# A change to a kernel

A Trainium2 kernel in Tile. Each change is traced through the code before it is run; then its result is given, and at the end why.

## The inputs

The reference program's inputs, by name, type and shape:

~~~text
x: float32 [32, 128, 128]
ctx_1024: float32 [32, 128, 128]
L0_attn_qn_w: float32 [128]
L0_attn_qn_b: float32 [128]
L0_attn_q_w: float32 [128, 128]
L0_attn_q_b: float32 [128]
L0_attn_kvn_w: float32 [128]
L0_attn_kvn_b: float32 [128]
L0_attn_kv_w: float32 [128, 256]
L0_attn_kv_b: float32 [256]
L0_attn_out_w: float32 [128, 128]
L0_attn_out_b: float32 [128]
L0_attn_ln_w: float32 [8]
L0_attn_ln_b: float32 [8]
L0_attn_rh_w: float32 [128, 1]
L0_attn_rh_b: float32 [1]
L0_xattn_w_kv: float32 [128, 2048]
L0_xattn_w_q: float32 [128, 1024]
L0_xattn_w_out1: float32 [1024, 128]
L0_xattn_w_out2: float32 [128, 128]
L0_xattn_gamma: float32 [128]
L0_ffn_router_weight: float32 [16, 128]
L0_ffn_e_bias: float32 [16]
L0_ffn_gate_w: float32 [16, 64, 128]
L0_ffn_up_w: float32 [16, 64, 128]
L0_ffn_down_w: float32 [16, 128, 64]
L0_ffn_sh_gate_w: float32 [128, 128]
L0_ffn_sh_up_w: float32 [128, 128]
L0_ffn_sh_down_w: float32 [128, 128]
L1_attn_w_qkv: float32 [384, 128]
L1_attn_w_out: float32 [128, 128]
L1_attn_sorf_signs: float32 [16, 4, 3, 64]
L1_attn_sorf_scales: float32 [16, 4, 64]
L1_xattn_w_q: float32 [128, 128]
L1_xattn_b_q: float32 [128]
L1_xattn_w_k: float32 [128, 128]
L1_xattn_b_k: float32 [128]
L1_xattn_w_v: float32 [128, 128]
L1_xattn_b_v: float32 [128]
L1_xattn_w_o: float32 [128, 128]
L1_xattn_b_o: float32 [128]
L1_ffn_gate_w: float32 [16, 128]
L1_ffn_expert_bias: float32 [16]
L1_ffn_w1: float32 [16, 128, 128]
L1_ffn_w2: float32 [16, 128, 128]
L1_ffn_w3: float32 [16, 128, 128]
L1_ffn_sw1: float32 [128, 128]
L1_ffn_sw2: float32 [128, 128]
L1_ffn_sw3: float32 [128, 128]
~~~

## The kernel

This version passes the check below. Parts that the changes do not touch are left out, as marked.

~~~python
from contextlib import ExitStack
import numpy as np
import concourse.bass as bass
import concourse.tile as tile
from concourse import mybir
from concourse._compat import with_exitstack
F32 = mybir.dt.float32
I32 = mybir.dt.int32
AF = mybir.ActivationFunctionType
ALU = mybir.AluOpType
AX = mybir.AxisListType
B, S, D = 32, 128, 128
T = B * S
GB = 4
GT = GB * S
NG = T // GT
NH, HD = 16, 8
XC, XD = 8, 64
E = 16
BIG = 1e30
def _constants():
# ... lines 22 to 28 left out
    head = (p[:, None] // HD) == np.arange(NH)[None, :]
# ... lines 30 to 44 left out
    scale = np.power(f4(10.0), np.linspace(0.0, mel, 4, dtype=f4) / f4(2595.0)) - f4(1.0)
# ... lines 46 to 58 left out
def _layout(i):
    col = lambda v: np.asarray(v).reshape(128, 1)
    rows = lambda v, n: np.broadcast_to(np.asarray(v).reshape(1, -1), (128, n))
# ... lines 62 to 68 left out
    pad = lambda a: np.concatenate([a, np.zeros((128 - len(a), a.shape[1]), a.dtype)], 0)
    return {
        "par": {
# ... lines 72 to 78 left out
            "out_b": col(i["L0_attn_out_b"]),
            "ln_w": col(np.tile(i["L0_attn_ln_w"], NH)),
            "ln_b": col(np.tile(i["L0_attn_ln_b"], NH)),
            "rh_w": col(i["L0_attn_rh_w"]),
            "rh_b": rows(i["L0_attn_rh_b"], 1),
            "gamma": col(i["L0_xattn_gamma"]),
            "e_bias": rows(i["L0_ffn_e_bias"], E),
            "s1": col(signs[:, 0, 0, :HD]),
            "s2": pad(signs[:, 0, 1, :].T),
            "s3": pad(signs[:, 0, 2, :].T),
            "g": pad(scales[:, 0, :32].T),
            "b_q": col(i["L1_xattn_b_q"]),
            "b_k": col(i["L1_xattn_b_k"]),
# ... lines 92 to 98 stand in the diff
            "k": kvw[:, :128],
            "ks": _swap(kvw[:, :128]),
            "v": kvw[:, 128:],
            "o": i["L0_attn_out_w"],
        },
        "w0x": {
# ... lines 105 to 107 left out
            "o1": chunks(i["L0_xattn_w_out1"]),
            "o2": i["L0_xattn_w_out2"],
        },
        "w0f": {
            "r": i["L0_ffn_router_weight"].T,
            "g": i["L0_ffn_gate_w"].reshape(1024, 128).T,
            "u": i["L0_ffn_up_w"].reshape(1024, 128).T,
            "d": chunks(i["L0_ffn_down_w"].transpose(0, 2, 1).reshape(1024, 128)),
            "sg": i["L0_ffn_sh_gate_w"].T,
# ... lines 117 to 132 left out
    out, at = {}, 0
# ... lines 134 to 144 left out
def general_decoder(ctx: ExitStack, tc: tile.TileContext, ins, spans, out: bass.AP):
    nc = tc.nc
    res = ctx.enter_context(tc.tile_pool(name="res", bufs=1))
    st = ctx.enter_context(tc.tile_pool(name="st", bufs=4))
    psum = ctx.enter_context(tc.tile_pool(name="psum", bufs=1, space=bass.MemoryType.PSUM))
    def sm(shape, name):
        return psum.tile(shape, F32, name=name, tag="sm", bufs=3)
    def sc(shape, name):
        return psum.tile(shape, F32, name=name, tag="sc", bufs=5)
    mm = nc.tensor.matmul
    def load(name, eng, tag=None):
        n = ins[name].shape[1]
        t = res.tile([128, n], F32, name="in_" + name, tag=tag or name)
        eng.dma_start(out=t, in_=ins[name])
        return _Pieces(t, spans[name])
    x = [res.tile([128, GT], F32, name=f"x{g}") for g in range(NG)]
    cx = [res.tile([128, GT], F32, name=f"ctx{g}") for g in range(NG)]
    def load_groups(tiles, src, eng):
        for g in range(NG):
            eng.dma_start(out=tiles[g], in_=src[:, bass.ts(g, GT)])
    K = load("const", nc.sync)
    W0A = load("w0a", nc.scalar)
    P = load("par", nc.scalar)
    load_groups(x, ins["x"], nc.sync)
    W0X = load("w0x", nc.sync, "wide")
    load_groups(cx, ins["ctx"], nc.sync)
    W0F = load("w0f", nc.sync)
    W1A = load("w1a", nc.sync)
    W1X = load("w1x", nc.sync)
    ident = K["ident"]
    ones = res.tile([128, 128], F32, name="ones")
    nc.vector.memset(ones, 1.0)
    mean128 = res.tile([128, 1], F32, name="mean128")
# ... lines 178 to 181 left out
        tiles = [res.tile(shape, F32, name=f"{name}{k}") for k in range(n)]
# ... lines 183 to 196 left out
    def rsqrt(dst, src):
        n = src.shape[1]
        t = st.tile([128, n], F32, name=f"newton{n}")
        nc.vector.tensor_scalar(t.bitcast(I32), src.bitcast(I32), 1, None, ALU.logical_shift_right)
        nc.vector.tensor_scalar(dst.bitcast(I32), t.bitcast(I32), -1.0, float(0x5F3759DF), ALU.mult, ALU.add)
        for _ in range(3):
            nc.vector.scalar_tensor_tensor(t, dst, -0.5, dst, ALU.mult, ALU.mult)
            nc.vector.tensor_tensor(t, t, src, ALU.mult)
            nc.vector.scalar_tensor_tensor(dst, t, 1.5, dst, ALU.add, ALU.mult)
    def spread(r, nb, name):
        p = sm([128, nb * S], name)
        for b in range(nb):
            mm(p[:, bass.ts(b, S)], lhsT=r[:, b : b + 1].to_broadcast([128, 128]), rhs=ident, start=True, stop=True)
        return p
    def centered(wk, src):
        pc = sm([128, GT], "pc")
        mm(pc, lhsT=K["center"], rhs=src, start=True, stop=True)
        xc = wk.tile([128, GT], F32, name="xc", bufs=2)
        nc.scalar.copy(xc, pc)
        sq = wk.tile([128, GT], F32, name="sq", bufs=2)
        nc.scalar.activation(sq, pc, AF.Square)
        return xc, sq
    def variance(sq, nb, eps, extra=0):
        pv = sm([128, nb + extra], "pv")
        for b in range(nb):
            mm(pv[:, b : b + 1], lhsT=sq[:, bass.ts(b, S)], rhs=mean128, start=True, stop=True)
        ve = st.tile([128, nb], F32, name=f"ve{nb}")
        nc.vector.tensor_scalar(ve, pv[:, 0:nb], eps, None, ALU.add)
        return pv, ve
    def layernorm(wk, src, dst):
        xc, sq = centered(wk, src)
        _, ve = variance(sq, GB, 1e-5)
        r = st.tile([128, GB], F32, name="r")
        rsqrt(r, ve)
        pr = spread(r, GB, "pr")
        nc.vector.tensor_tensor(dst, xc, pr, ALU.mult)
    def four(ap):
        return ap.rearrange("p (b s) -> p b s", b=GB)
    def rep(ap, n, at):
        ap = ap.unsqueeze(at)
        shape = list(ap.shape)
        shape[at] = n
        return ap.to_broadcast(shape)
    def values8(src, w, b):
        pv = sm([128, NH, HD], "pval")
        mm(pv, lhsT=src[:, bass.ts(b, S)], rhs=w, start=True, stop=True)
# ... lines 243 to 245 left out
    def add_projected(g, w, aT, bias):
        po = sm([128, GT], "proj")
        mm(po, lhsT=w, rhs=aT, start=True, stop=True)
        nc.vector.scalar_tensor_tensor(x[g], po, bias, x[g], ALU.add, ALU.add)
# ... lines 250 to 261 left out
    def grouped(head, per=GB):
# ... lines 263 to 269 left out
    def attention8(wk, head, w_v, bv, scale, finish):
        made, aTs = grouped(head), {}
        quarters = [slice(32 * c, 32 * c + 32) for c in range(4)]
        def shifts(u, _):
            g, b = divmod(u, GB)
            tok = bass.ts(b, S)
            _, q, _, _, kb = made(u)
# ... lines 277 to 284 left out
            nc.vector.tensor_tensor(mb, rep(pm, 4, 1), rep(K["r_in_32"], S, 2), ALU.mult)
            return mb
        def weights(u, mb):
            g, b = divmod(u, GB)
            tok = bass.ts(b, S)
            src, _, qb, k, _ = made(u)
# ... lines 291 to 296 left out
            for p in ps:
                es.append(wk.tile([128, 4, S], F32, name="e", bufs=8))
                nc.scalar.activation(es[-1], p, AF.Exp, scale=scale)
            return es, values8(src, w_v, b)
        def average(u, made_):
# ... lines 302 to 310 left out
            pt = sm([128, S], "pt")
            nc.tensor.transpose(pt, a.rearrange("p h d -> p (h d)"), ident)
            if b == 0:
                aTs[g] = wk.tile([128, GT], F32, name="aT", bufs=2)
# ... lines 315 to 318 left out
    def l0_attn():
        wk = phase("l0a")
        scale = 1.0 / float(np.sqrt(HD))
# ... lines 322 to 324 left out
        pb = sm([128, 5], "pbias")
# ... lines 326 to 333 left out
        bf = wk.tile([128, 5], F32, name="bf", bufs=1)
# ... lines 335 to 339 left out
        def head(g):
            xc, sq = centered(wk, x[g])
            pv, ve = variance(sq, GB, 1e-5, extra=GB)
            for b in range(GB):
                mm(pv[:, GB + b : GB + b + 1], lhsT=xc[:, bass.ts(b, S)], rhs=P["rh_w"], start=True, stop=True)
            r1 = st.tile([128, GB], F32, name="r1")
            rsqrt(r1, ve)
            rad = st.tile([128, GB], F32, name="rad")
# ... lines 348 to 352 left out
            v2 = st.tile([128, GB], F32, name="v2")
# ... lines 354 to 356 left out
            r12 = st.tile([128, GB], F32, name="r12")
# ... lines 358 to 377 left out
                yc = wk.tile([128, GT], F32, name="yc", bufs=2)
                nc.scalar.copy(yc, pc)
                ysq = wk.tile([128, GT], F32, name="sq", bufs=2)
# ... lines 381 to 421 left out
    def l0_xattn():
        wk = phase("l0x")
        scale = float(XD**-0.5)
        HB = 2
        HT = HB * S
        o2m = st.tile([128, 1], F32, name="o2m")
        nc.vector.tensor_reduce(o2m, W0X["o2"], AX.X, ALU.add)
        nc.vector.tensor_scalar(o2m, o2m, -1.0 / 128, None, ALU.mult)
        o2c = wk.tile([128, 128], F32, name="o2c", bufs=1)
        nc.vector.tensor_scalar(o2c, W0X["o2"], o2m, None, ALU.add)
        normed = {}
# ... lines 433 to 458 left out
        halves = [slice(64 * r, 64 * r + 64) for r in range(2)]
# ... lines 460 to 523 left out
                aTs[u // HB] = wk.tile([128, XC, HT], F32, name="aT", bufs=1)
# ... lines 525 to 534 left out
        def finish(w, aT):
# ... lines 536 to 546 left out
            o1 = wk.tile([128, HT], F32, name="o1", bufs=2)
            nc.scalar.activation(o1, po, AF.Relu)
            pc = sm([128, HT], "po2")
            mm(pc, lhsT=o2c, rhs=o1, start=True, stop=True)
            yc = wk.tile([128, HT], F32, name="yc2", bufs=2)
            nc.scalar.copy(yc, pc)
            ysq = wk.tile([128, HT], F32, name="ysq2", bufs=2)
            nc.scalar.activation(ysq, pc, AF.Square)
            _, ve = variance(ysq, HB, 1e-5)
            r = st.tile([128, HB], F32, name="r2")
            rsqrt(r, ve)
            pr = spread(r, HB, "pr2")
            nc.vector.scalar_tensor_tensor(yc, yc, P["gamma"], pr, ALU.mult, ALU.mult)
            nc.vector.tensor_tensor(x[g][:, cols], x[g][:, cols], yc, ALU.add)
        pipeline(NG * GB, shifts, weights, average)
    NBR = 8
# ... lines 563 to 566 left out
        for _ in range(k):
# ... lines 568 to 575 left out
    def route_groups(lg, wk):
# ... lines 577 to 582 left out
        for d, at in ((1, 0), (2, 3), (3, 5)):
# ... lines 584 to 597 left out
        comb = wk.tile([128, NBR, E], F32, name="comb", bufs=2)
        nc.vector.scalar_tensor_tensor(comb, v, 2.5, rep(den, E, 2), ALU.mult, ALU.mult)
        return comb
    def route_softmax(lg, wk):
# ... lines 602 to 616 left out
        comb = wk.tile([128, NBR, E], F32, name="comb", bufs=2)
        nc.vector.tensor_tensor(comb, v, rep(den, E, 2), ALU.mult)
        return comb
    def mixture(tag, W, route, per, last):
        wk = phase(tag)
        nch = E // per
        sel = wk.tile([E, E, 128 // per], F32, name="sel", bufs=1)
        nc.vector.tensor_copy(sel, rep(ident[0:E, 0:E], 128 // per, 2))
        sel = sel.rearrange("p e i -> p (e i)")
        hs = [wk.tile([128, GT], F32, name=f"hx{g}", bufs=1) for g in range(NG)]
        def head(n):
            lg = sm([128, NBR, E], "logits")
# ... lines 629 to 642 left out
        def experts(g, comb):
            pt = sm([E, GB, S], "pct")
            for b in range(GB):
                nc.tensor.transpose(pt[:, b, :], comb[:, b, :], ident)
            cT = wk.tile([E, GT], F32, name="cT", bufs=2)
            nc.scalar.copy(cT, pt.rearrange("p b s -> p (b s)"))
            y = sm([128, GT], "y")
            for c in range(nch + 1):
                if c < nch:
                    wg, wu, wd = (W[k][:, bass.ts(c, 128)] for k in "gud")
                else:
                    wg, wu, wd = W["sg"], W["su"], W["sd"]
# ... lines 655 to 658 left out
                sg = wk.tile([128, GT], F32, name="sg", bufs=3)
                nc.scalar.activation(sg, pg, AF.Silu)
                nc.vector.tensor_tensor(sg, sg, pu, ALU.mult)
                if c < nch:
                    pb = sc([128, GT], "pcomb")
# ... lines 664 to 676 left out
    def l1_attn():
        wk = phase("l1a")
# ... lines 679 to 683 left out
        mm(p1, lhsT=had, rhs=w1, start=True, stop=True)
# ... lines 685 to 687 left out
        mm(p2, lhsT=had[:, 0:NF], rhs=w2, start=True, stop=True)
# ... lines 689 to 695 left out
        nc.vector.tensor_tensor(feat, rep(mh, NH, 1), rep(K["head"], NF, 2), ALU.mult)
        nrm = wk.tile([128, NH, NF], F32, name="nrm", bufs=1)
        nc.vector.tensor_scalar(nrm, rep(K["head"], NF, 2), -0.5, None, ALU.mult)
# ... lines 699 to 717 left out
        def body(g, made):
# ... lines 719 to 725 left out
            aT = wk.tile([128, GT], F32, name="aT", bufs=1)
            for b in range(GB):
# ... lines 728 to 747 left out
                pt = sm([128, S], "pt")
# ... lines 749 to 754 left out
    def l1_xattn():
        wk = phase("l1x")
        scale = 1.0 / float(np.sqrt(HD))
        def head(g):
# ... lines 759 to 761 left out
            for name, src in (("q", h), ("k", cx[g])):
# ... lines 763 to 767 left out
                for j in range(4):
                    eng = nc.vector if j % 2 else nc.gpsimd
# ... lines 770 to 772 left out
        attention8(
            wk, head, W1X["v"], P["b_v"], scale, lambda g, aT: add_projected(g, W1X["o"], aT, P["b_o"])
        )
    phases, late = [], {}
    def phase(name):
        return phases[-1].enter_context(tc.tile_pool(name=name, bufs=2, reuse_waits="tile"))
# ... lines 779 to 786 left out
    for layer in layers:
        with ExitStack() as stack:
            phases.append(stack)
            layer()
        if layer is l0_xattn:
            late["w1f"] = load("w1f", nc.sync, "wide")
@with_exitstack
def fast_decoder(ctx: ExitStack, tc: tile.TileContext, ins, spans, out: bass.AP):
    nc = tc.nc
    res = ctx.enter_context(tc.tile_pool(name="res", bufs=1))
    st = ctx.enter_context(tc.tile_pool(name="st", bufs=4))
# ... lines 798 to 819 stand in the diff
    W1A = load("w1a", nc.sync)
    W1X = load("w1x", nc.sync)
# ... lines 822 to 829 stand in the diff
        nc.vector.memset(ones_by_4[:, i, bass.ts(i, HD)], 1.0)
    off = res.tile([128, 2 * S], F32, name="off")
    nc.gpsimd.memset(off, 0.0)
    phi_bias = res.tile([128, 1], F32, name="phi_bias")
    nc.vector.memset(phi_bias, float(-0.5 * np.log(32.0)))
    def ring(n, shape, name, fill):
        tiles = [res.tile(shape, F32, name=f"{name}{k}") for k in range(n)]
# ... lines 837 to 843 left out
    def ones_last(t):
        w = t.shape[-1]
# ... lines 846 to 848 left out
    def rsqrt(dst, src):
        n = src.shape[1]
        t = st.tile([128, n], F32, name=f"newton{n}")
        nc.vector.tensor_scalar(t.bitcast(I32), src.bitcast(I32), 1, None, ALU.logical_shift_right)
        nc.vector.tensor_scalar(dst.bitcast(I32), t.bitcast(I32), -1.0, float(0x5F3759DF), ALU.mult, ALU.add)
        for _ in range(3):
# ... lines 855 to 887 stand in the diff
        ap = ap.unsqueeze(at)
        shape = list(ap.shape)
        shape[at] = n
        return ap.to_broadcast(shape)
    def values8(src, w, b):
        pv = sm([128, NH, HD], "pval")
        mm(pv, lhsT=src[:, bass.ts(b, S)], rhs=w, start=True, stop=True)
# ... lines 895 to 904 stand in the diff
            later = head(k + 1) if k + 1 < n else None
            body(k, ready)
            ready = later
    def pipeline(n, *stages):
        state = {}
        for t in range(n + len(stages) - 1):
            for k, stage in enumerate(stages):
                if 0 <= t - k < n:
                    state[t - k] = stage(t - k, state.get(t - k))
    def grouped(head, per=GB):
        made = {}
        def get(u):
            for h in (u // per, (u + 1) // per):
                if h not in made and h < NG * GB // per:
                    made[h] = head(h)
            return made[u // per]
        return get
    def attention8(wk, head, w_v, scale, finish):
        made, aTs, pairs = grouped(head), {}, {}
        quarters = [slice(32 * c, 32 * c + 32) for c in range(4)]
        def weights(u, _):
            g, b = divmod(u, GB)
            tok = bass.ts(b, S)
            src, qb, k = made(u)
# ... lines 929 to 932 left out
            for p in ps:
                es.append(wk.tile([128, 2, 4, S], F32, name="e", bufs=4))
                nc.scalar.activation(es[-1], p, AF.Exp, scale=scale)
            pv = sm([128, 4, 4, HD], "pval")
# ... lines 937 to 941 left out
        def average(u, made_):
# ... lines 943 to 947 left out
            for what in range(2):
                for i in range(4):
                    for j, rows in enumerate(quarters):
                        mm(
                            po[rows, what, b % 2, :],
# ... lines 953 to 957 left out
            if b == 0:
                aTs[g] = wk.tile([128, GT], F32, name="aT", bufs=2)
# ... lines 960 to 968 left out
        pipeline(NG * GB, weights, average)
    def in_range(wk, rec):
        t = wk.tile([128, 2 * S], F32, name="in_range", bufs=2)
        nc.gpsimd.tensor_scalar(t, rec, 1e-25, 1e20, ALU.max, ALU.min)
# ... lines 973 to 983 stand in the diff
        wf = wk.tile([128, 640], F32, name="wf", bufs=1)
        nc.vector.tensor_scalar(wf[:, 0:256], W0A.tile[:, 0:256], P["qn_w"], None, ALU.mult)
        nc.vector.tensor_scalar(wf[:, 256:640], W0A.tile[:, 256:640], P["kvn_w"], None, ALU.mult)
        pb = sm([128, 5], "pbias")
        for n in range(5):
            mm(
                pb[:, n : n + 1],
                lhsT=W0A.tile[:, bass.ts(n, 128)],
                rhs=P["qn_b"] if n < 2 else P["kvn_b"],
                start=True,
                stop=True,
# ... lines 995 to 1028 stand in the diff
                for s, table in ((n, "cos0"), (n + 1, "sin0")):
                    ps = sm([128, GT], "pqk")
                    mm(ps, lhsT=wf[:, bass.ts(s, 128)], rhs=h, start=True, stop=True)
                    y = wk.tile([128, GT], F32, name="rot" + table[:3], bufs=2)
                    nc.vector.scalar_tensor_tensor(
                        four(y), four(ps), bf[:, s : s + 1], rep(K[table], GB, 1), ALU.add, ALU.mult
                    )
                    t.append(y)
                y = t[0]
                nc.vector.tensor_tensor(y, t[0], t[1], ALU.add)
                pc = sm([128, GT], "pc8")
                mm(pc, lhsT=K["center8"], rhs=y, start=True, stop=True)
                yc = wk.tile([128, GT], F32, name="yc", bufs=2)
                nc.scalar.copy(yc, pc)
                ysq = wk.tile([128, GT], F32, name="sq", bufs=2)
                nc.scalar.activation(ysq, pc, AF.Square)
                p8 = sm([128, GB, NH], "p8")
                for b in range(GB):
                    mm(p8[:, b, :], lhsT=ysq[:, bass.ts(b, S)], rhs=K["mean8"], start=True, stop=True)
                f = st.tile([128, GB, NH], F32, name="f8")
                nc.vector.tensor_tensor(f, p8, rep(rad2, NH, 2), ALU.mult)
                nc.vector.tensor_scalar(f, f, 1e-5, None, ALU.add)
                f2 = st.tile([128, GB, NH], F32, name="f82")
                rsqrt(f2.rearrange("p b h -> p (b h)"), f.rearrange("p b h -> p (b h)"))
# ... lines 1053 to 1056 left out
                for b in range(GB):
                    mm(
                        ps[:, bass.ts(b, S)],
                        lhsT=fx[:, bass.ts(b, NH), :].rearrange("p h d -> p (h d)"),
                        rhs=ident,
# ... lines 1062 to 1064 left out
                nc.vector.tensor_tensor(yc, yc, ps, ALU.mult)
                if name == "k":
                    plain = wk.tile([128, GT], F32, name=name, bufs=2)
                    nc.vector.tensor_scalar(plain, yc, P["ln_w"], P["ln_b"], ALU.mult, ALU.add)
                    heads.append(plain)
                    continue
                by4 = wk.tile([128, 4, GT], F32, name=name + "b", bufs=2)
                for j in range(4):
                    w, c = lnw4[:, j : j + 1], lnb4[:, j : j + 1]
                    if j:
                        nc.scalar.activation(by4[:, j, :], yc, AF.Identity, bias=c, scale=w)
                    else:
                        nc.gpsimd.tensor_scalar(by4[:, j, :], yc, w, c, ALU.mult, ALU.add)
                heads.append(by4)
            return h, *heads
        attention8(
            wk,
# ... lines 1082 to 1105 stand in the diff
                t = wk.tile([128, XC, HT], F32, name=name + "T", bufs=2)
                for c in range(0, XC, 2):
                    ps = sm([128, 2, HT], "pqk")
                    for d in range(2):
                        mm(
                            ps[:, d, :],
                            lhsT=W0X[name][:, bass.ts(c + d, 128)],
                            rhs=src[:, cols],
# ... lines 1114 to 1118 left out
                    else:
                        nc.scalar.copy(t[:, c : c + 2, :], ps)
                qk.append(t)
            return qk
        made, avs, sums_of = grouped(head, HB), {}, {}
        halves = [slice(64 * r, 64 * r + 64) for r in range(2)]
        def weights(u, _):
            tok = bass.ts(u % HB, S)
            qT, kT = made(u)
            es = []
            for n in range(2):
# ... lines 1130 to 1134 left out
                for p in ps:
                    es.append(wk.tile([128, 4, S], F32, name="e", bufs=8))
# ... lines 1137 to 1183 left out
        def normalize(u, rec):
            w, b = divmod(u, HB)
            if b < HB - 1:
                return
            av = avs.pop(w)
            ps = [sc([128, 2, HT], "wide_rec") for _ in range(4)]
            for n in range(2):
                for j, p in enumerate(ps):
                    rows = bass.ts(j, 32)
                    mm(p[:, n, :], lhsT=K["widen"][rows, bass.ts(n, 128)], rhs=rec[rows, :], start=True, stop=True)
            by_n = av.rearrange("p (n j) t -> p n j t", n=2)
            for j, p in enumerate(ps):
                nc.vector.tensor_tensor(by_n[:, :, j, :], by_n[:, :, j, :], p, ALU.mult)
            finish(w, av)
        def finish(w, aT):
            g, half = divmod(w, GB // HB)
            cols = bass.ts(half, HT)
            po = sm([128, HT], "po1")
            for c in range(XC):
                mm(
                    po,
                    lhsT=W0X["o1"][:, bass.ts(c, 128)],
                    rhs=aT[:, c, :],
                    start=(c == 0),
                    stop=(c == XC - 1),
# ... lines 1209 to 1226 stand in the diff
        m = v.shape[1]
        eq = st.tile([128, m, n], F32, name=f"eq{n}", bufs=2)
        top = st.tile([128, m], F32, name=f"top{n}", bufs=2)
        for _ in range(k):
            nc.vector.tensor_reduce(top, v, AX.X, ALU.max)
            nc.vector.tensor_tensor(eq, v, rep(top, n, 2), ALU.is_equal)
            nc.vector.tensor_tensor(eq, eq, rep(desc, m, 1), ALU.mult)
            nc.vector.tensor_reduce(top, eq, AX.X, ALU.max)
# ... lines 1235 to 1238 left out
    def route_groups(lg, wk):
        s = wk.tile([128, NBR, E], F32, name="s", bufs=2)
        nc.scalar.activation(s, lg, AF.Sigmoid)
        v = wk.tile([128, NBR, E], F32, name="v", bufs=2)
        nc.vector.tensor_tensor(v, s, rep(P["e_bias"], NBR, 1), ALU.add)
        v4 = v.rearrange("p b (q e) -> p (b q) e", e=4)
        pairs = wk.tile([128, NBR * 4, 6], F32, name="pairs", bufs=2)
        for d, at in ((1, 0), (2, 3), (3, 5)):
            w = 4 - d
            nc.vector.tensor_tensor(pairs[:, :, at : at + w], v4[:, :, 0:w], v4[:, :, d:4], ALU.add)
        gs = wk.tile([128, NBR, 4], F32, name="gs", bufs=2)
        nc.vector.tensor_reduce(gs.rearrange("p b q -> p (b q)"), pairs, AX.X, ALU.max)
# ... lines 1251 to 1256 left out
        den = st.tile([128, NBR], F32, name="den")
        nc.vector.tensor_reduce(den, v, AX.X, ALU.add)
        nc.vector.tensor_scalar(den, den, 1e-20, None, ALU.add)
        nc.vector.reciprocal(den, den)
        comb = wk.tile([128, NBR, E], F32, name="comb", bufs=2)
        nc.vector.scalar_tensor_tensor(comb, v, 2.5, rep(den, E, 2), ALU.mult, ALU.mult)
        return comb
    def route_softmax(lg, wk):
        s = wk.tile([128, NBR, E], F32, name="s", bufs=2)
        nc.vector.tensor_copy(s, lg)
        v = wk.tile([128, NBR, E], F32, name="v", bufs=2)
        nc.vector.tensor_tensor(v, s, rep(P["expert_bias"], NBR, 1), ALU.add)
        pick(v, E, 4, K["desc16"])
# ... lines 1270 to 1272 left out
        top = st.tile([128, NBR], F32, name="rtop")
        nc.vector.tensor_reduce(top, v, AX.X, ALU.max)
        nc.vector.tensor_tensor(v, v, rep(top, E, 2), ALU.subtract)
        nc.scalar.activation(v, v, AF.Exp)
        den = st.tile([128, NBR], F32, name="den")
        nc.vector.tensor_reduce(den, v, AX.X, ALU.add)
        nc.vector.reciprocal(den, den)
        comb = wk.tile([128, NBR, E], F32, name="comb", bufs=2)
# ... lines 1281 to 1296 stand in the diff
                        lhsT=hs[g][:, bass.ts(b, S)],
                        rhs=W["r"],
# ... lines 1299 to 1316 stand in the diff
                    wg, wu, wd = W["sg"], W["su"], W["sd"]
                pg = sc([128, GT], "pg")
                mm(pg, lhsT=wg, rhs=hs[g], start=True, stop=True)
                pu = sc([128, GT], "pu")
                mm(pu, lhsT=wu, rhs=hs[g], start=True, stop=True)
                sg = wk.tile([128, GT], F32, name="sg", bufs=3)
# ... lines 1323 to 1341 stand in the diff
        NF = 32
        had = K["hadamard"][0:64, :]
        w1 = wk.tile([64, NH, HD], F32, name="fw1", bufs=1)
        nc.vector.tensor_tensor(w1, rep(P["s2"][0:64, :], HD, 2), rep(had[:, 0:HD], NH, 1), ALU.mult)
        p1 = sm([64, NH, HD], "fp1")
        mm(p1, lhsT=had, rhs=w1, start=True, stop=True)
        w2 = wk.tile([64, NH, HD], F32, name="fw2", bufs=1)
        nc.vector.tensor_tensor(w2, p1, rep(P["s3"][0:64, :], HD, 2), ALU.mult)
        p2 = sm([NF, NH, HD], "fp2")
        mm(p2, lhsT=had[:, 0:NF], rhs=w2, start=True, stop=True)
        w3 = wk.tile([NF, NH, HD], F32, name="fw3", bufs=1)
        nc.vector.tensor_tensor(w3, p2, rep(P["g"][0:NF, :], HD, 2), ALU.mult)
        p3 = sm([128, NF], "fp3")
        nc.tensor.transpose(p3, w3.rearrange("p h d -> p (h d)"), ident[0:NF, 0:NF])
        mh = wk.tile([128, NF], F32, name="mh", bufs=1)
        nc.vector.tensor_scalar(mh, p3, P["s1"], 1.0 / 4096, ALU.mult, ALU.mult)
        feat = wk.tile([128, NH, NF], F32, name="feat", bufs=1)
        nc.vector.tensor_tensor(feat, rep(mh, NH, 1), rep(K["head"], NF, 2), ALU.mult)
        nrm = wk.tile([128, NH, NF], F32, name="nrm", bufs=1)
        nc.vector.tensor_scalar(nrm, rep(K["head"], NF, 2), -0.5, None, ALU.mult)
# ... lines 1362 to 1368 stand in the diff
                for w, table in ((name, "cos1"), (name + "s", "sin1")):
                    ps = sm([128, GT], "pqk")
                    mm(ps, lhsT=W1A[w], rhs=h, start=True, stop=True)
                    y = wk.tile([128, GT], F32, name="rot" + table[:3], bufs=2)
                    nc.vector.tensor_tensor(four(y), four(ps), rep(K[table], GB, 1), ALU.mult)
                    t.append(y)
# ... lines 1375 to 1377 left out
                nc.scalar.activation(y2, y, AF.Square)
                rot += [y, y2]
            return h, rot
        def body(g, made):
            h, (q, q2, k, k2) = made
            qphi = wk.tile([128, 4, GT], F32, name="qphi", bufs=2)
            for c in range(4):
                ps = sc([128, GT], "pphi")
                mm(ps, lhsT=feat[:, bass.ts(c, 128)], rhs=q, start=True, stop=False)
                mm(ps, lhsT=nrm[:, bass.ts(c, 128)], rhs=q2, start=False, stop=True)
                nc.scalar.activation(qphi[:, c, :], ps, AF.Exp, bias=phi_bias)
            aT = wk.tile([128, GT], F32, name="aT", bufs=1)
            for b in range(GB):
                tok = bass.ts(b, S)
                v = values8(h, W1A["v"], b)
                ps = sc([128, 4, 128], "pkphi")
# ... lines 1394 to 1396 left out
                nc.scalar.activation(kphi, ps, AF.Exp, bias=phi_bias)
# ... lines 1398 to 1401 left out
                nc.vector.tensor_tensor(sb, pS, rep(rep(K["q_of_32"], 4, 1), HD + 1, 3), ALU.mult)
# ... lines 1403 to 1405 left out
                den = st.tile([128, NH], F32, name="den16")
                nc.vector.tensor_scalar(den, po[:, :, HD], 1e-6, None, ALU.max)
                nc.vector.reciprocal(den, den)
                a = wk.tile([128, NH, HD], F32, name="a", bufs=3)
                nc.vector.tensor_tensor(a, po[:, :, 0:HD], rep(den, HD, 2), ALU.mult)
# ... lines 1411 to 1427 stand in the diff
                mm(ps, lhsT=W1X[name], rhs=src, start=True, stop=True)
                plain = wk.tile([128, GT], F32, name=name, bufs=2)
                nc.scalar.activation(plain, ps, AF.Identity, bias=P["b_" + name])
                if name == "k":
                    heads.append(plain)
                    continue
                by4 = wk.tile([128, 4, GT], F32, name=name + "b", bufs=2)
                for j in range(4):
                    eng = nc.vector if j % 2 else nc.gpsimd
                    eng.tensor_scalar(by4[:, j, :], plain, K["h_in_4"][:, j : j + 1], None, ALU.mult)
# ... lines 1438 to 1444 stand in the diff
            phases.append(stack)
            wk = phase("ok")
            zero = wk.tile([128, 2 * S], F32, name="zero", bufs=1)
            nc.vector.tensor_scalar(zero, off, 0.0, None, ALU.is_equal)
            low = wk.tile([128, 1], F32, name="low", bufs=1)
            nc.vector.tensor_reduce(low, zero, AX.X, ALU.min)
            pt = sm([1, 128], "plow")
            nc.tensor.transpose(pt, low, ident)
            lowest = wk.tile([1, 1], F32, name="lowest", bufs=1)
            nc.vector.tensor_reduce(lowest, pt, AX.X, ALU.min)
            flag = res.tile([1, 1], I32, name="flag")
            nc.vector.tensor_scalar(flag, lowest, 0.5, None, ALU.is_lt)
        return nc.values_load(
            flag[0:1, 0:1], min_val=0, max_val=1, skip_runtime_bounds_check_because="a comparison made it"
        )
# ... lines 1460 to 1465 stand in the diff
        kinds.update(banks)
        space = bass.MemoryType.PSUM
        psums.append(
            phases[-1].enter_context(tc.tile_pool(name=name + "p", bufs=1, space=space, reuse_waits="tile"))
        )
        return phases[-1].enter_context(tc.tile_pool(name=name, bufs=2, reuse_waits="tile"))
# ... lines 1472 to 1479 left out
    for layer in layers:
        with ExitStack() as stack:
            phases.append(stack)
            layer()
        if layer is l0_xattn:
            late["w1f"] = load("w1f", nc.sync, "wide")
# ... lines 1486 to 1492 left out
def kernel(**inputs):
# ... lines 1494 to 1503 left out
    ins = {
# ... lines 1505 to 1512 left out
~~~

## The check

Each version is built for the chip and then run in the instruction-level simulator with its race detector on. The run must end, and the outputs must be finite and agree with the reference within bounds. A version can fail by a data race, a semaphore race, a deadlock, NaN or inf, wrong values, a read of memory that it has not written, or a refusal by the build. The simulator fills memory that was never written with NaN and refuses most reads of bytes that still belong to an earlier tile. Tile gives a tile its slot at its first write; tiles of one tag take their slots in the order in which the code first writes them, while other ready work may be reordered; a deadlock over slots is found when the kernel is built.

## Change 1, to the kernel above

~~~diff
--- before.py
+++ after.py
@@ -92,7 +92,11 @@
             "b_v": col(i["L1_xattn_b_v"]),
             "b_o": col(i["L1_xattn_b_o"]),
             "expert_bias": rows(i["L1_ffn_expert_bias"], E),
+            "out_b_rows": rows(i["L0_attn_out_b"], D),
+            "gamma_rows": rows(i["L0_xattn_gamma"], D),
+            "b_o_rows": rows(i["L1_xattn_b_o"], D),
         },
+        "xt": {"x": i["x"].reshape(B, S, D).transpose(1, 0, 2).reshape(S, B * D)},
         "w0a": {
             "q": i["L0_attn_q_w"],
             "qs": _swap(i["L0_attn_q_w"]),
@@ -798,22 +802,23 @@
     kinds = {}
     def of_psum(tag):
         return lambda shape, name: psums[-1].tile(shape, F32, name=name, tag=tag, bufs=kinds[tag])
-    sm, sc, wide, sums = (of_psum(tag) for tag in ("sm", "sc", "wide", "sums"))
+    sm, sc, wide, sums, quad = (of_psum(tag) for tag in ("sm", "sc", "wide", "sums", "quad"))
     mm = nc.tensor.matmul
     def load(name, eng, tag=None):
         n = ins[name].shape[1]
         t = res.tile([128, n], F32, name="in_" + name, tag=tag or name)
         eng.dma_start(out=t, in_=ins[name])
         return _Pieces(t, spans[name])
-    x = [res.tile([128, GT], F32, name=f"x{g}") for g in range(NG)]
+    x = [res.tile([128, GB, D], F32, name=f"x{g}") for g in range(NG)]
     cx = [res.tile([128, GT], F32, name=f"ctx{g}") for g in range(NG)]
     def load_groups(tiles, src, eng):
         for g in range(NG):
             eng.dma_start(out=tiles[g], in_=src[:, bass.ts(g, GT)])
-    K = load("const", nc.sync)
+    K = load("const", nc.scalar)
+    for g in range(NG):
+        nc.sync.dma_start(out=x[g].rearrange("p b f -> p (b f)"), in_=ins["xt"][:, bass.ts(g, GT)])
     W0A = load("w0a", nc.scalar)
     P = load("par", nc.scalar)
-    load_groups(x, ins["x"], nc.sync)
     W0X = load("w0x", nc.sync, "wide")
     load_groups(cx, ins["ctx"], nc.sync)
     W0F = load("w0f", nc.sync)
@@ -822,8 +827,10 @@
     ident = K["ident"]
     ones = res.tile([128, 128], F32, name="ones")
     nc.vector.memset(ones, 1.0)
-    mean128 = res.tile([128, 1], F32, name="mean128")
-    nc.vector.memset(mean128, 1.0 / 128)
+    halves = {}
+    for e in (-0.5, 0.5):
+        halves[e] = res.tile([128, 1], F32, name=f"half{len(halves)}")
+        nc.vector.memset(halves[e], e)
     ones_by_4 = res.tile([128, 4, 4 * HD], F32, name="ones_by_4")
     nc.vector.memset(ones_by_4, 0.0)
     for i in range(4):
@@ -855,33 +862,31 @@
             nc.vector.scalar_tensor_tensor(t, dst, -0.5, dst, ALU.mult, ALU.mult)
             nc.vector.tensor_tensor(t, t, src, ALU.mult)
             nc.vector.scalar_tensor_tensor(dst, t, 1.5, dst, ALU.add, ALU.mult)
-    def spread(r, nb, name):
-        p = sm([128, nb * S], name)
-        for b in range(nb):
-            mm(p[:, bass.ts(b, S)], lhsT=r[:, b : b + 1].to_broadcast([128, 128]), rhs=ident, start=True, stop=True)
-        return p
-    def centered(wk, src):
-        pc = sm([128, GT], "pc")
-        mm(pc, lhsT=K["center"], rhs=src, start=True, stop=True)
-        xc = wk.tile([128, GT], F32, name="xc", bufs=2)
-        nc.scalar.copy(xc, pc)
-        sq = wk.tile([128, GT], F32, name="sq", bufs=2)
-        nc.scalar.activation(sq, pc, AF.Square)
-        return xc, sq
-    def variance(sq, nb, eps, extra=0):
-        pv = sm([128, nb + extra], "pv")
-        for b in range(nb):
-            mm(pv[:, b : b + 1], lhsT=sq[:, bass.ts(b, S)], rhs=mean128, start=True, stop=True)
-        ve = st.tile([128, nb], F32, name=f"ve{nb}")
-        nc.vector.tensor_scalar(ve, pv[:, 0:nb], eps, None, ALU.add)
-        return pv, ve
-    def layernorm(wk, src, dst):
-        xc, sq = centered(wk, src)
-        _, ve = variance(sq, GB, 1e-5)
-        r = st.tile([128, GB], F32, name="r")
-        rsqrt(r, ve)
-        pr = spread(r, GB, "pr")
-        nc.vector.tensor_tensor(dst, xc, pr, ALU.mult)
+    def power(src, add, exponent, name):
+        t = st.tile(list(src.shape), F32, name=name)
+        nc.gpsimd.tensor_scalar(t, src, add, None, ALU.add)
+        nc.gpsimd.tensor_tensor(t, t, halves[exponent].to_broadcast(list(src.shape)), ALU.pow)
+        return t
+    def moments(src):
+        n = src.shape[1]
+        parts = st.tile([128, n, 6], F32, name=f"parts{n}")
+        mv = st.tile([128, n, 2], F32, name=f"mv{n}")
+        for b in range(n):
+            nc.vector.bn_stats(parts[:, b, :], src[:, b, :])
+            nc.vector.bn_aggr(mv[:, b, :], parts[:, b, :])
+        return mv
+    def normalized(wk, g, mv, r, dst):
+        n = wk.tile([128, GB, D], F32, name="xn", bufs=2)
+        for b in range(GB):
+            eng = nc.gpsimd if b % 2 else nc.vector
+            eng.tensor_scalar(n[:, b, :], x[g][:, b, :], mv[:, b, 0:1], r[:, b : b + 1], ALU.subtract, ALU.mult)
+        pt = sm([128, GB, S], "pxn")
+        for b in range(GB):
+            nc.tensor.transpose(pt[:, b, :], n[:, b, :], ident)
+        nc.scalar.copy(dst, pt.rearrange("p b s -> p (b s)"))
+    def layernorm(wk, g, dst):
+        mv = moments(x[g])
+        normalized(wk, g, mv, power(mv[:, :, 1], 1e-5, -0.5, "r"), dst)
     def four(ap):
         return ap.rearrange("p (b s) -> p b s", b=GB)
     def rep(ap, n, at):
@@ -895,10 +900,13 @@
         v = v9()
         nc.vector.tensor_copy(v[:, :, 0:HD], pv)
         return v
-    def add_projected(g, w, aT, bias):
-        po = sm([128, GT], "proj")
-        mm(po, lhsT=w, rhs=aT, start=True, stop=True)
-        nc.vector.scalar_tensor_tensor(x[g], po, bias, x[g], ALU.add, ALU.add)
+    def by_token(lhs, w, n=GB):
+        po = sm([128, n, D], "proj")
+        for b in range(n):
+            mm(po[:, b, :], lhsT=lhs[:, bass.ts(b, S)], rhs=w, start=True, stop=True)
+        return po
+    def add_projected(g, w, aT):
+        nc.vector.tensor_tensor(x[g], x[g], by_token(aT, w), ALU.add)
     def staggered(n, head, body):
         ready = head(0)
         for k in range(n):
@@ -973,11 +981,13 @@
         nc.gpsimd.tensor_tensor(t, t, rec, ALU.subtract)
         nc.gpsimd.tensor_tensor(off, off, t, ALU.add)
     def folded_bias(w, bv, b, name):
-        p = sm([128, 1], name)
-        mm(p, lhsT=w, rhs=bv, start=True, stop=True)
-        t = res.tile([128, 1], F32, name=name)
+        p = sm([128, D], name)
+        mm(p, lhsT=bv.to_broadcast([128, 128]), rhs=w, start=True, stop=True)
+        t = res.tile([128, D], F32, name=name)
         nc.vector.tensor_tensor(t, p, b, ALU.add)
         return t
+    def add_bias(g, bias):
+        nc.gpsimd.tensor_tensor(x[g], x[g], rep(bias, GB, 1), ALU.add)
     def l0_attn():
         wk = phase("l0a", attention8_psum)
         scale = 1.0 / float(np.sqrt(HD))
@@ -995,34 +1005,32 @@
             )
         bf = wk.tile([128, 5], F32, name="bf", bufs=1)
         nc.vector.tensor_tensor(bf, pb, P["bias5"], ALU.add)
-        bias = folded_bias(W0A["o"], bf[:, 4:5], P["out_b"], "bias0a")
+        bias = folded_bias(W0A["o"], bf[:, 4:5], P["out_b_rows"], "bias0a")
         lnw4 = wk.tile([128, 4], F32, name="lnw4", bufs=1)
         nc.vector.tensor_scalar(lnw4, K["h_in_4"], P["ln_w"], None, ALU.mult)
         lnb4 = wk.tile([128, 4], F32, name="lnb4", bufs=1)
         nc.vector.tensor_scalar(lnb4, K["h_in_4"], P["ln_b"], None, ALU.mult)
         def head(g):
-            xc, sq = centered(wk, x[g])
-            pv, ve = variance(sq, GB, 1e-5, extra=GB)
+            mv = moments(x[g])
+            r1 = power(mv[:, :, 1], 1e-5, -0.5, "r1")
+            v2 = st.tile([128, GB], F32, name="v2")
+            nc.gpsimd.tensor_tensor(v2, mv[:, :, 1], r1, ALU.mult)
+            nc.gpsimd.tensor_tensor(v2, v2, r1, ALU.mult)
+            r2 = power(v2, 1e-5, -0.5, "r2")
+            back = power(v2, 1e-5, 0.5, "back")
+            nc.gpsimd.tensor_tensor(r2, r2, r1, ALU.mult)
+            h = wk.tile([128, GT], F32, name="h", bufs=2)
+            normalized(wk, g, mv, r2, h)
+            add_bias(g, bias)
+            pv = sm([128, GB], "pv")
             for b in range(GB):
-                mm(pv[:, GB + b : GB + b + 1], lhsT=xc[:, bass.ts(b, S)], rhs=P["rh_w"], start=True, stop=True)
-            r1 = st.tile([128, GB], F32, name="r1")
-            rsqrt(r1, ve)
+                mm(pv[:, b : b + 1], lhsT=h[:, bass.ts(b, S)], rhs=P["rh_w"], start=True, stop=True)
             rad = st.tile([128, GB], F32, name="rad")
-            nc.vector.tensor_tensor(rad, pv[:, GB:], r1, ALU.mult)
+            nc.vector.tensor_tensor(rad, pv, back, ALU.mult)
             nc.vector.tensor_scalar(rad, rad, P["rh_b"], 0.01, ALU.add, ALU.mult)
             nc.vector.tensor_scalar(rad, rad, 0.5, 2.0, ALU.max, ALU.min)
             rad2 = st.tile([128, GB], F32, name="rad2")
             nc.vector.tensor_tensor(rad2, rad, rad, ALU.mult)
-            v2 = st.tile([128, GB], F32, name="v2")
-            nc.vector.tensor_tensor(v2, pv[:, 0:GB], r1, ALU.mult)
-            nc.vector.tensor_tensor(v2, v2, r1, ALU.mult)
-            nc.vector.tensor_scalar(v2, v2, 1e-5, None, ALU.add)
-            r12 = st.tile([128, GB], F32, name="r12")
-            rsqrt(r12, v2)
-            nc.vector.tensor_tensor(r12, r12, r1, ALU.mult)
-            pr = spread(r12, GB, "pr")
-            h = wk.tile([128, GT], F32, name="h", bufs=2)
-            nc.vector.tensor_tensor(h, xc, pr, ALU.mult)
             heads = []
             for n, name in ((0, "q"), (2, "k")):
                 t = []
@@ -1082,24 +1090,19 @@
             head,
             wf[:, 512:640],
             scale,
-            lambda g, aT: add_projected(g, W0A["o"], aT, bias),
+            lambda g, aT: add_projected(g, W0A["o"], aT),
         )
     def l0_xattn():
         wk = phase("l0x", l0_xattn_psum)
         scale = float(XD**-0.5)
         HB = 2
         HT = HB * S
-        o2m = st.tile([128, 1], F32, name="o2m")
-        nc.vector.tensor_reduce(o2m, W0X["o2"], AX.X, ALU.add)
-        nc.vector.tensor_scalar(o2m, o2m, -1.0 / 128, None, ALU.mult)
-        o2c = wk.tile([128, 128], F32, name="o2c", bufs=1)
-        nc.vector.tensor_scalar(o2c, W0X["o2"], o2m, None, ALU.add)
         normed = {}
         def head(u):
             g, half = divmod(u, GB // HB)
             if half == 0:
                 normed[g] = wk.tile([128, GT], F32, name="h", bufs=2)
-                layernorm(wk, x[g], normed[g])
+                layernorm(wk, g, normed[g])
             cols = bass.ts(half, HT)
             qk = []
             for name, src in (("q", normed[g]), ("k", cx[g])):
@@ -1209,18 +1212,16 @@
                 )
             o1 = wk.tile([128, HT], F32, name="o1", bufs=2)
             nc.scalar.activation(o1, po, AF.Relu)
-            pc = sm([128, HT], "po2")
-            mm(pc, lhsT=o2c, rhs=o1, start=True, stop=True)
-            yc = wk.tile([128, HT], F32, name="yc2", bufs=2)
-            nc.scalar.copy(yc, pc)
-            ysq = wk.tile([128, HT], F32, name="ysq2", bufs=2)
-            nc.scalar.activation(ysq, pc, AF.Square)
-            _, ve = variance(ysq, HB, 1e-5)
-            r = st.tile([128, HB], F32, name="r2")
-            rsqrt(r, ve)
-            pr = spread(r, HB, "pr2")
-            nc.vector.scalar_tensor_tensor(yc, yc, P["gamma"], pr, ALU.mult, ALU.mult)
-            nc.vector.tensor_tensor(x[g][:, cols], x[g][:, cols], yc, ALU.add)
+            pc = by_token(o1, W0X["o2"], HB)
+            mv = moments(pc)
+            r = power(mv[:, :, 1], 1e-5, -0.5, "r2x")
+            for b in range(HB):
+                xb = x[g][:, half * HB + b, :]
+                t = wk.tile([128, D], F32, name="yc2", bufs=2)
+                nc.vector.scalar_tensor_tensor(
+                    t, pc[:, b, :], mv[:, b, 0:1], P["gamma_rows"], ALU.subtract, ALU.mult
+                )
+                nc.vector.scalar_tensor_tensor(xb, t, r[:, b : b + 1], xb, ALU.mult, ALU.add)
         pipeline(NG * GB, weights, average, normalize)
     NBR = 8
     def pick(v, n, k, desc):
@@ -1281,16 +1282,21 @@
         nc.vector.tensor_tensor(comb, v, rep(den, E, 2), ALU.mult)
         return comb
     def mixture(tag, W, route, per, last):
-        wk = phase(tag)
+        wk = phase(tag, mixture_psum)
         nch = E // per
-        sel = wk.tile([E, E, 128 // per], F32, name="sel", bufs=1)
-        nc.vector.tensor_copy(sel, rep(ident[0:E, 0:E], 128 // per, 2))
+        nq = nch // 4
+        sel = wk.tile([128, 4, 128 // per], F32, name="sel", bufs=1)
+        nc.vector.tensor_copy(sel, rep(K["r_in_32"], 128 // per, 2))
         sel = sel.rearrange("p e i -> p (e i)")
+        padded = []
+        for n in range(2):
+            padded.append(wk.tile([128, NBR, 4, 32], F32, name=f"padded{n}", bufs=1))
+            nc.gpsimd.memset(padded[-1], 0.0)
         hs = [wk.tile([128, GT], F32, name=f"hx{g}", bufs=1) for g in range(NG)]
         def head(n):
             lg = sm([128, NBR, E], "logits")
             for g in range(n * NBR // GB, (n + 1) * NBR // GB):
-                layernorm(wk, x[g], hs[g])
+                layernorm(wk, g, hs[g])
                 for b in range(GB):
                     mm(
                         lg[:, g * GB + b - n * NBR, :],
@@ -1299,18 +1305,26 @@
                         start=True,
                         stop=True,
                     )
-            return route(lg, wk)
+            comb = padded[n % 2]
+            nc.gpsimd.tensor_copy(comb[:, :, :, 0:4], route(lg, wk).rearrange("p b (j r) -> p b j r", j=4))
+            return comb.rearrange("p b j r -> p b (j r)")
         def body(n, comb):
             for g in range(n * NBR // GB, (n + 1) * NBR // GB):
                 experts(g, comb[:, bass.ts(g % (NBR // GB), GB), :])
         def experts(g, comb):
-            pt = sm([E, GB, S], "pct")
+            pt = sm([128, GB, S], "pct")
             for b in range(GB):
                 nc.tensor.transpose(pt[:, b, :], comb[:, b, :], ident)
-            cT = wk.tile([E, GT], F32, name="cT", bufs=2)
+            cT = wk.tile([128, GT], F32, name="cT", bufs=2)
             nc.scalar.copy(cT, pt.rearrange("p b s -> p (b s)"))
-            y = sm([128, GT], "y")
-            for c in range(nch + 1):
+            y = sums([128, GT], "y")
+            order = [nq * j + i for i in range(nq) for j in range(4)] + [nch]
+            for k, c in enumerate(order):
+                if k % 4 == 0 and c < nch:
+                    share = quad([128, 4, GT], "share")
+                    for j in range(4):
+                        rows = bass.ts(j, 32)
+                        mm(share[:, j, :], lhsT=sel[rows, bass.ts(k // 4, 128)], rhs=cT[rows, :], start=True, stop=True)
                 if c < nch:
                     wg, wu, wd = (W[k][:, bass.ts(c, 128)] for k in "gud")
                 else:
@@ -1323,19 +1337,20 @@
                 nc.scalar.activation(sg, pg, AF.Silu)
                 nc.vector.tensor_tensor(sg, sg, pu, ALU.mult)
                 if c < nch:
-                    pb = sc([128, GT], "pcomb")
-                    mm(
-                        pb,
-                        lhsT=sel[:, bass.ts(c, 128)],
-                        rhs=cT,
-                        start=True,
-                        stop=True,
-                    )
-                    nc.vector.tensor_tensor(sg, sg, pb, ALU.mult)
-                mm(y, lhsT=wd, rhs=sg, start=(c == 0), stop=(c == nch))
-            nc.vector.tensor_tensor(x[g], x[g], y, ALU.add)
+                    nc.vector.tensor_tensor(sg, sg, share[:, k % 4, :], ALU.mult)
+                mm(y, lhsT=wd, rhs=sg, start=(k == 0), stop=(k == nch and not last))
+            t = wk.tile([128, GT], F32, name="y", bufs=2)
             if last:
-                nc.sync.dma_start(out=out[:, bass.ts(g, GT)], in_=x[g])
+                for b in range(GB):
+                    mm(y[:, bass.ts(b, S)], lhsT=x[g][:, b, :], rhs=ident, start=False, stop=(b == GB - 1))
+                nc.scalar.copy(t, y)
+                nc.sync.dma_start(out=out[:, bass.ts(g, GT)], in_=t)
+                return
+            nc.scalar.copy(t, y)
+            pt = sm([128, GB, D], "pyt")
+            for b in range(GB):
+                nc.tensor.transpose(pt[:, b, :], t[:, bass.ts(b, S)], ident)
+            nc.vector.tensor_tensor(x[g], x[g], pt, ALU.add)
         staggered(NG * GB // NBR, head, body)
     def l1_attn():
         wk = phase("l1a")
@@ -1362,7 +1377,7 @@
         feat, nrm = (t.rearrange("p h f -> p (h f)") for t in (feat, nrm))
         def head(g):
             h = wk.tile([128, GT], F32, name="h", bufs=2)
-            layernorm(wk, x[g], h)
+            layernorm(wk, g, h)
             rot = []
             for name in "qk":
                 t = []
@@ -1411,17 +1426,16 @@
                 pt = sm([128, S], "pt")
                 nc.tensor.transpose(pt, a.rearrange("p h d -> p (h d)"), ident)
                 nc.scalar.copy(aT[:, tok], pt)
-            po = sm([128, GT], "proj")
-            mm(po, lhsT=W1A["o"], rhs=aT, start=True, stop=True)
-            nc.vector.tensor_tensor(x[g], x[g], po, ALU.add)
+            add_projected(g, W1A["o"], aT)
         staggered(NG, head, body)
     def l1_xattn():
         wk = phase("l1x", attention8_psum)
         scale = 1.0 / float(np.sqrt(HD))
-        bias = folded_bias(W1X["o"], P["b_v"], P["b_o"], "bias1x")
+        bias = folded_bias(W1X["o"], P["b_v"], P["b_o_rows"], "bias1x")
         def head(g):
             h = wk.tile([128, GT], F32, name="h", bufs=2)
-            layernorm(wk, x[g], h)
+            layernorm(wk, g, h)
+            add_bias(g, bias)
             heads = []
             for name, src in (("q", h), ("k", cx[g])):
                 ps = sm([128, GT], "pqk")
@@ -1438,7 +1452,7 @@
                 heads.append(by4)
             return cx[g], *heads
         attention8(
-            wk, head, W1X["v"], scale, lambda g, aT: add_projected(g, W1X["o"], aT, bias)
+            wk, head, W1X["v"], scale, lambda g, aT: add_projected(g, W1X["o"], aT)
         )
     def not_ok():
         with ExitStack() as stack:
@@ -1460,6 +1474,7 @@
     phases, psums, late = [], [], {}
     plain_psum = {"sm": 3, "sc": 5}
     l0_xattn_psum = {"sm": 3, "sc": 4, "sums": 1}
+    mixture_psum = {"sm": 1, "sc": 2, "sums": 1, "quad": 1}
     attention8_psum = {"sm": 2, "sums": 2, "wide": 2}
     def phase(name, banks=plain_psum):
         kinds.clear()
~~~

### Trace

1. Diff hunks, in order.
 - `_layout`: three row-broadcast entries in "par" and a token-major array "xt".
 - Pools and loads: a PSUM tag `quad`; `x[g]` becomes `[128, GB, D]`, loaded from `ins["xt"]`; `const` moves to the scalar queue.
 - Constants: `mean128` goes, a dict `halves` of two `[128,1]` tiles comes.
 - Norm helpers: `spread`, `centered`, `variance` go; `power`, `moments`, `normalized` come; `layernorm` now takes `g`. Its only PSUM tile is `pxn`, tag `sm`.
 - Projection: `by_token` (tag `sm`); `folded_bias` gives rows; `add_bias` runs on gpsimd.
 - `l0_attn`, `l0_xattn`: heads and `finish` are rewritten over the helpers.
 - `mixture`: phase with `mixture_psum`; `padded`, a 128-row `sel`, `share` (tag `quad`), `y` (tag `sums`), a new tail.
 - `l1_attn`, `l1_xattn`: new calls.
 - Banks: `mixture_psum = {"sm": 1, "sc": 2, "sums": 1, "quad": 1}`.

2. Layout. `reshape(B, S, D).transpose(1, 0, 2)` puts token s on the partition and (b, f) on the free axis. A group slice of 512 columns is 4 batches by 128 features, matching `x[g].rearrange("p b f -> p (b f)")`. The code that packs `_layout` into `ins` is left out, so the name "xt" reaching `ins` is not visible here. The `_rows` entries are `[128, D]`, as their users need.

3. Name check: does `halves` inside `power` meet the list `halves = [slice(64 * r, ...)]`? That list is local to `l0_xattn`, while `power` closes over the dict of `fast_decoder`. Keys -0.5 and 0.5 are the two exponents used, and both tiles are filled by a memset before any layer.

4. Engines and memories. `power` reads `mv` and writes `st` tiles, all SBUF, so gpsimd touches no PSUM. `add_bias` reads `x[g]` and a `res` tile, also SBUF. `bn_stats` on `pc` is a vector read of PSUM with one tensor input, which the Trainium skill's PSUM page allows. In `finish`, `pc[:, b, :]` is the only PSUM tensor of its instruction. The gpsimd copy into `padded` reads `comb`, an SBUF tile. For `ALU.pow` on gpsimd the Trainium skill does not say.

5. Arithmetic of `l0_attn`. `r1 = (var+1e-5)^-0.5`, `v2 = var*r1^2`, `r2 = (v2+1e-5)^-0.5 * r1`. The radius formerly used `xc*r1`; now `h` carries `r2` in full, and `back = (v2+1e-5)^0.5` removes the extra factor, leaving r1. `add_bias` follows the reads of `x[g]` in `normalized`, and Tile tracks that write-after-read. The result agrees.

6. `folded_bias`: lhsT is `bv` broadcast over 128 columns, so every output row is `bv.T @ w`, and the row-form bias adds to it. `by_token` with lhsT a token block of `aT` gives token by feature, the layout of `x[g]`. Both fit.

7. Bank sum for the mixture. `quad` is `[128, 4, GT]` fp32, 4*512*4 = 8192 bytes, four banks. The total is 1 + 2 + 1 + 4 = 8 banks, exactly what a partition has. The four K=32 matmuls of one `share` lie in different row tiles. The skill's PSUM page warns that different row tiles must not write one bank together; here `share[:, j, :]` is bank j, so each row tile has its own. Space fits, but only by leaving `sm` a single slot.

8. Expert order. With 8 chunks, nq = 2 and order = 0, 2, 4, 6, 1, 3, 5, 7, then 8. At k = 0 and k = 4 a `share` is made from `sel` columns 0..127 and 128..255. Quadrant j holds experts 4j..4j+3, because `route(...)` is viewed as `(j r)` with j=4 and placed at columns 32j..32j+3. Chunk 2j+i covers the two experts 4j+2i and 4j+2i+1, which the selector columns match. The unused columns of `padded` are zeroed by the memset, so no unwritten byte enters the transpose.

9. Can one `sm` slot serve the mixture's `head`? The lines, in program order:
 - `lg = sm([128, NBR, E], "logits")`, made once per head.
 - `for g in range(n * NBR // GB, (n + 1) * NBR // GB):` with NBR = 8 and GB = 4. For n = 0 this is g = 0, 1; for n = 1 it is g = 2, 3; the last head, n = 3, takes g = 6, 7. Every head has two trips.
 - `layernorm(wk, g, hs[g])`, which calls `normalized`, which makes `pt = sm([128, GB, S], "pxn")`.
 - The matmuls into `lg[:, g * GB + b - n * NBR, :]`.

10. First trips by hand, n = 0, with slots given at first write.
 - g = 0: the transposes write `pxn`, which takes the one `sm` slot. `nc.scalar.copy(dst, pt...)` reads it into `hs[0]`, and the slot is released.
 - g = 0, b = 0: the first matmul into `lg[:, 0, :]` gives `lg` the slot. Columns 0..3 of the NBR axis are written.
 - g = 1: `normalized` needs a new `pxn`, so its first transpose must wait until `lg` is released.
 - `lg` still has accessors: matmuls into `lg[:, 4..7, :]`, then the reads in `route(lg, wk)`. Those matmuls have `lhsT=hs[g]` with g = 1.
 - `hs[1]` is written only by the copy out of the second `pxn`.

11. Does this form a cycle? The second `pxn` waits for `lg`'s release, the release waits for the g = 1 matmuls, those wait for `hs[1]`, and `hs[1]` waits for the second `pxn`. All four edges are firm.

12. Could reordering open it? Tiles of a tag are first written in code order: pxn(0), lg, pxn(1). Writing pxn(1) before `lg` would break that order. Were the slot given at the `tile()` call instead, `lg` would hold it even before pxn(0), and the block would come sooner. Does `kinds` truly hold 1? `of_psum` reads `kinds[tag]` at the call, and the phase does `kinds.clear()` and `kinds.update(banks)` with `mixture_psum`. It does. Earlier mixture code had `plain_psum`, three `sm` slots, so `lg` could be held while others turned over.

13. Remaining places, briefly. In `l0_attn` with `sm` at 2, `pxn`, `pv`, `pqk`, `pc8`, `p8` are each consumed without needing a later `sm` tile while held. In `experts`, `pct` is copied out before `pyt` is made, and `y` lives in `sums`. The last mixture adds `x[g][:, b, :]` transposed through `ident` into `y` with `start=False` after a started group, which accumulates on set bits. None of these shows a fault.

14. Weighing. The one certain fault is the slot cycle of steps 9 to 12: it occurs in every mixture head, on every schedule, and is found when the kernel is built. Most operand refusals come earlier in the build but none is shown by the printed lines; the unseen points are the `pow` operation and the packing of "xt". The forecast is a deadlock over the single `sm` slot.

Verdict before the run: it deadlocks (chance of passing: 3 in 100).

### Result

The version deadlocked.

~~~text
DeadlockException: Deadlock detected!
Tile xn_6994 (needed by I-6996, InstTensorScalarPtr from kernel.py::882) is waiting for a slot of tag 'xn' (without tag= or offset=, a tile's tag is its name) of pool 'l0f' (bufs=2); all of that tag's slots are held by xn_6876, xn_6966.
Tile pxn_6881 (needed by I-6882, InstMatmult from kernel.py::885) is waiting for a slot of tag 'sm' of pool 'l0fp' (bufs=1); all of that tag's slots are held by logits_6834.
Tile mv4_7642 (needed by I-7644, InstBNStatsAggregate from kernel.py::876) is waiting for a slot of tag 'mv4' (without tag= or offset=, a tile's tag is its name) of pool 'st' (bufs=4); all of that tag's slots are held by mv4_6982, mv4_7284, mv4_7312, mv4_7614.
Tile sg_7114 (needed by I-7115, InstActivation from kernel.py::1337) is waiting for a slot of tag 'sg' (without tag= or offset=, a tile's tag is its name) of pool 'l0f' (bufs=3); all of that tag's slots are held by sg_7087, sg_7096, sg_7105.
Tile pg_7124 (needed by I-7125, InstMatmult from kernel.py::1333) is waiting for a slot of tag 'sc' of pool 'l0fp' (bufs=2); all of that tag's slots are held by pg_7110, pu_7112.
If the tiles on a line above must be live at the same time, raise bufs= for their tag or give some of them another tag.
  line 1524, in kernel: with tile.TileContext(nc) as tc:
~~~

## Trying a fix

Steps 9 to 12 found it. The message's `pxn_6881`, needed by the transpose at line 885, waits in `l0fp` for the one `sm` slot that `logits_6834` holds. A repair must finish both layernorms of a head before `lg` is first written.

~~~diff
--- before.py
+++ after.py
@@ -1295,7 +1295,8 @@
         hs = [wk.tile([128, GT], F32, name=f"hx{g}", bufs=1) for g in range(NG)]
         def head(n):
+            for g in range(n * NBR // GB, (n + 1) * NBR // GB):
+                layernorm(wk, g, hs[g])
             lg = sm([128, NBR, E], "logits")
             for g in range(n * NBR // GB, (n + 1) * NBR // GB):
-                layernorm(wk, g, hs[g])
                 for b in range(GB):
                     mm(
~~~

Each `pxn` is now copied into its own `hs[g]` before `lg` takes the `sm` slot, and `route` frees it without needing another `sm` tile. `pct` and `pyt` are likewise held one at a time. The banks stay at 1 + 2 + 1 + 4 = 8. What remains is whatever the build stop hid: `ALU.pow` on gpsimd past the checks at the call, and values in the new mixture tail. None shows a fault in the printed lines, so passing is likely. Chance of passing: 88 in 100.

The patched version passed the check.

The run confirms that the reordered `head` builds and passes; the patched version was not run on a chip. The patch cures the fault and keeps every part of the change, the single `sm` slot included. It gives up one overlap: the first group's matmuls into `lg` now wait until the second group's `pxn` has been copied out. The "must" of the plan was too strong: as the message says, giving one of the tiles another tag is also a way to break such a wait, and that was not tried here.

## Why change 1 failed

The rule, from the way slots are given and from the message: a tile that holds the only slot of its tag must not need another tile of that tag before its last use.

Before the change `plain_psum` gave `sm` three slots, so `lg` could keep one while the tiles of `layernorm` took turns in the others. `mixture_psum` leaves one. The fault lies in the ordering of the code against that count, and the build finds it before there is a program to run.

On a chip. The build stops while the instructions are being ordered, so no program exists and nothing reaches a chip.

The trace in hindsight. Steps 9 to 12 decided it, and they hold: they follow `pxn`, `lg`, `pxn` through one `sm` slot. Step 7's recount holds too: 4 × 512 × 4 = 8192 bytes for `share`, and 1 + 2 + 1 + 4 = 8 banks.

Steps 2 and 4 left open the packing of "xt", which rests on left-out lines, and `ALU.pow` on gpsimd. The patched version keeps both, so the build and the simulator accept them; on a chip they were not run. Step 13 names no second fault, and the code it covers also stands in the patched version.

To carry over. When a change cuts the slots of a tag, look for any tile of that tag whose last use depends on a further tile of the same tag, such as one live across a loop whose later trips call a helper that takes it. Count the slots needed together, later trips included, not only the total of banks.
